# A change to a kernel

A Trainium2 kernel in raw Bass. Each change is traced through the code before it is run; then its result is given, and at the end why.

## The inputs

The reference program's inputs, by name, type and shape:

~~~text
L0_attn_a_x: float32 [4, 2048, 512]
L0_attn_a_Wq: float32 [512, 1024]
L0_attn_a_Wk: float32 [512, 1024]
L0_attn_a_Wv: float32 [512, 1024]
L0_attn_a_Wo: float32 [1024, 512]
L0_attn_a_bo: float32 [512]
L0_attn_b_q_w: float32 [512, 512]
L0_attn_b_k_w: float32 [512, 512]
L0_attn_b_v_w: float32 [512, 512]
L0_attn_b_Wq: float32 [16, 16, 32]
L0_attn_b_Wk: float32 [16, 16, 32]
L0_attn_b_g_w: float32 [256, 512]
L0_attn_b_g_b: float32 [256]
L0_attn_b_base_decay_logits: float32 [16, 16]
L0_attn_b_out_w: float32 [512, 512]
L0_attn_b_out_b: float32 [512]
L0_attn_b_ln_g: float32 [512]
L0_attn_b_ln_b: float32 [512]
L0_ffn_rhs: float32 [512, 512]
~~~

## The kernel

This version passes the check below. Parts that the changes do not touch are left out, as marked.

~~~python
from contextlib import ExitStack
import numpy as np
import concourse.bass as bass
from concourse import mybir
F32 = mybir.dt.float32
F16 = mybir.dt.float16
BF16 = mybir.dt.bfloat16
U32 = mybir.dt.uint32
ALU = mybir.AluOpType
ACT = mybir.ActivationFunctionType
AX_X = mybir.AxisListType.X
ABSMAX = bass.bass_isa.ReduceOp.absmax
P = 128
BATCH, SEQ, D = 4, 2048, 512
KD = D // P
T = 256
C = T // P
TILES = BATCH * SEQ // T
PER_SEQ = SEQ // T
HA, DA = 16, 64
PAIRS = HA // 2
VA = DA + 1
GROUPS = [(0, 1, 2), (3, 4, 5), (6, 7)]
INNER_A = HA * DA
KA = INNER_A // P
EPS_A = 0.001
HB, DB, R = 16, 32, 16
BB = HB * DB // P
HPB = HB // BB
MID = 64
LN_EPS = 1e-5
INT8_MAX = 127.0
MAGIC = 1.5 * 2.0 ** 23
PREPARE = ([("norm_a", c) for c in range(C)] + [("xT_a", c) for c in range(C)]
           + [("v_a", c, g) for c in range(C) for g in range(2)])
FINISH = [(n, 1, c) for c in range(C) for n in ("norm_f", "qT_f", "mm_f")]
BODY = [("norm_f", 1, 0), ("qk_a", 0), ("norm_f", 1, 1), ("qk_a", 1), ("qk_a", 2), ("qT_f", 1, 0), ("qk_a", 3),
        ("mm_f", 1, 0), ("bias_a", 0), ("qk_a", 4), ("qT_f", 1, 1), ("qk_a", 5), ("mm_f", 1, 1), ("bias_a", 1),
        ("qk_a", 6), ("kt_a", 0, 0), ("qk_a", 7),
        ("s_a", 0, 0, 0), ("s_a", 0, 0, 1), ("kt_a", 0, 1), ("s_a", 0, 1, 0), ("s_a", 0, 1, 1),
        ("o_a", 0, 0), ("s_a", 0, 2, 0), ("s_a", 0, 2, 1), ("u_a", 0, 0), ("o_a", 0, 1), ("u_a", 0, 1),
        ("o_a", 0, 2), ("u_a", 0, 2),
        ("kt_a", 1, 0), ("s_a", 1, 0, 0), ("s_a", 1, 0, 1), ("kt_a", 1, 1), ("aT_a", 0, 0), ("aT_a", 0, 1),
        ("s_a", 1, 1, 0), ("s_a", 1, 1, 1), ("wo_a", 0), ("norm_f", 0, 0),
        ("o_a", 1, 0), ("s_a", 1, 2, 0), ("s_a", 1, 2, 1), ("u_a", 1, 0), ("o_a", 1, 1), ("u_a", 1, 1),
        ("qT_f", 0, 0), ("o_a", 1, 2), ("mm_f", 0, 0), ("u_a", 1, 2), ("keep_a",),
        ("norm_b", 0), ("aT_a", 1, 0), ("aT_a", 1, 1), ("norm_a", 0), ("xT_b", 0), ("norm_a", 1),
        ("wo_a", 1), ("norm_f", 0, 1),
        ("xT_a", 0), ("xT_a", 1), ("v_b", 0), ("v_a", 0, 0), ("qT_f", 0, 1), ("v_a", 0, 1), ("mm_f", 0, 1),
        ("norm_b", 1), ("v_a", 1, 0), ("g_b", 0), ("v_a", 1, 1), ("xT_b", 1),
        ("q_b", 0), ("q_b", 1), ("qr_b", 0), ("k_b", 0), ("qr_b", 1), ("k_b", 1), ("g_b", 1), ("kr_b", 0),
        ("v_b", 1), ("kT_b", 0), ("kr_b", 1), ("s_b", 0, 0), ("s_b", 0, 1), ("s_b", 0, 2), ("s_b", 0, 3),
        ("kT_b", 1), ("y_b", 0, 0), ("y_b", 0, 1), ("u_b", 0),
        ("s_b", 1, 0), ("s_b", 1, 1), ("s_b", 1, 2), ("s_b", 1, 3), ("out_b", 0), ("norm_o", 0),
        ("y_b", 1, 0), ("y_b", 1, 1), ("u_b", 1), ("out_b", 1), ("norm_o", 1)]
FIRST = [s for s in BODY if s not in FINISH]
LAST = [s for s in BODY if s not in PREPARE]
NO_BANK = ("norm_a", "norm_f", "norm_b", "norm_o", "keep_a", "bias_a")
BANKS = 8
SETUP_UNITS = 25
def units(order):
    return [s for s in order if s[0] not in NO_BANK]
USES = len(units(BODY)) // BANKS
assert len(units(BODY)) % BANKS == 0
LEAD = [(PREPARE, -1, SETUP_UNITS), (FIRST, 0, SETUP_UNITS + len(units(PREPARE)))]
LOOP_UNITS = LEAD[1][2] + len(units(FIRST))
TAIL = [(LAST, TILES - 1, LOOP_UNITS + (TILES - 2) * len(units(BODY)))]
TAIL.append((FINISH, TILES, TAIL[0][2] + len(units(LAST))))
def hybrid_kernel(nc, x, Wq, Wk, Wv, Wo, bo, q_w, k_w, v_w, Wqr, Wkr, g_w, g_b, logits, out_w, out_b, ln_g, ln_b,
                  rhs, tables, out):
    ctx = ExitStack()
    with ctx:
        def sb(name, shape, dt=F32):
            return ctx.enter_context(nc.sbuf_tensor(name, shape, dt))
        def sem(name):
            return ctx.enter_context(nc.semaphore(name))
        wa = {n: (sb(f"w{n}_hi", [P, KD, INNER_A], F16), sb(f"w{n}_lo", [P, KD, INNER_A], F16)) for n in "qkv"}
        wo = (sb("wo_hi", [P, KA, D], F16), sb("wo_lo", [P, KA, D], F16))
        wb = {n: (sb(f"wb{n}_hi", [P, KD, D], F16), sb(f"wb{n}_lo", [P, KD, D], F16)) for n in "qkv"}
        wg = (sb("wg_hi", [P, KD, HB * R], F16), sb("wg_lo", [P, KD, HB * R], F16))
        wout = sb("wout", [P, KD, D])
        rhs_q = sb("rhs_q", [P, KD, D], BF16)
        rankq = sb("rankq", [P, 2, BB, P])
# ... lines 84 to 86 left out
        SQ, SK, SV, SO, SBQ, SBK, SBV, SBG = range(8)
# ... lines 88 to 130 left out
        state_b = sb("state_b", [P, BB, P])
        recip_d = sb("recip_d", [P, len(GROUPS), 6])
        region = sb("region", [P, 9248])
        def part(at, *shape):
            n = int(np.prod(shape))
            names = "abcd"[:len(shape)]
            return region[:, at:at + n].rearrange(f"p ({' '.join(names)}) -> p {' '.join(names)}",
                                                  **dict(zip(names, shape)))
        def halves(at, *shape):
            n = int(np.prod(shape)) // 2
            return region[:, at:at + n].bitcast(F16).rearrange("p (k t) -> p k t", k=shape[0])
        qk = part(0, PAIRS, 2, T)
        va = part(4096, C, HA, VA)
        ktok = part(6176, INNER_A)
        attn = part(7200, INNER_A)
        aT_hi = halves(8224, KA, P)
        aT_lo = halves(8736, KA, P)
        rot = part(0, 2, 2, BB, T)
        khT = part(0, C, BB, P)
        khat = part(1024, C, HB, DB)
        yT = part(2048, C, BB, P)
        u_tmp = part(3072, BB, P)
        vb = part(6176, C, D)
        gate = part(7200, C, HB * R)
        qh = part(7712, BB, T)
        stage = [region[:, 0:4096], region[:, 4096:8192]]
        pow_d = part(8192, BB, P)
        pow_i = part(8704, BB, P)
        k_decay_t = xin[:, 0, :].rearrange("p (b s) -> p b s", b=BB)
        rank_n = scores[:, :, :].rearrange("p j (b f) -> p j b f", b=BB)
        logit = sb("logit", [P, BB])
        squares_d = sb("squares_d", [P, 8, BB])
        squares_i = sb("squares_i", [P, 8, BB])
        absmax = sb("absmax", [P, 8])
        absall = sb("absall", [P, 8])
        exponent = sb("exponent", [P, 8])
        marks = sb("marks", [P, 16])
        ps = [ctx.enter_context(nc.psum_tensor(f"bank{i}", [P, 512], F32)) for i in range(BANKS)]
        full = [sem(f"bank{i}_full") for i in range(BANKS)]
        empty = [sem(f"bank{i}_empty") for i in range(BANKS)]
        hi_done = {n: sem(f"hi_done_{n}") for n in ("xT_a", "aT_a0", "aT_a1", "xT_b")}
        stat = {n: sem(f"stats_{n}") for n in ("a", "f0", "f1", "b", "o")}
        mv = {n: sem(f"mean_var_{n}") for n in ("a", "f0", "f1", "b", "o")}
# ... lines 174 to 209 left out
        kdec_ready = sem("k_decay_ready")
        wmax = sem("weights_max")
        wmax_all = sem("weights_max_all")
        wscale = sem("weights_scale")
        w_hi = sem("weights_hi")
        kdec_used = sem("k_decay_used")
        rmax = sem("rhs_max")
        rmax_all = sem("rhs_max_all")
        ready = {n: sem(f"setup_done_{n}") for n in ("pool", "act", "dve")}
        def after_setup(eng):
            for n in ready:
                eng.wait_ge(ready[n], 1)
        class Tile:
            def __init__(self, eng, order, t, base, looped=False):
                self.eng, self.unit = eng, {s: base + n for n, s in enumerate(units(order))}
                off = USES if looped else 0
                top = (base + len(self.unit) - 1) // BANKS + 1
                if looped:
                    self.use = {k: eng.snap(t * USES + (k - off)) for k in range(base // BANKS, top + 1)}
                    v = [eng.snap(t * C + j) for j in range(1 - C, 2 * C + 1)]
                    self.dmas = eng.snap(t * 16 + 16)
                    self.next_dmas = eng.snap(t * 16 + 32)
                    self.tiles = eng.snap(t + 1)
                else:
                    self.use = {k: k for k in range(base // BANKS, top + 1)}
                    v = [t * C + j for j in range(1 - C, 2 * C + 1)]
                    self.dmas, self.next_dmas, self.tiles = t * 16 + 16, t * 16 + 32, t + 1
                self.prev, self.chunk, self.next = v[0:C], v[C:2 * C], v[2 * C:3 * C]
                self.first = not looped and t <= 0
                self.final = not looped and t == TILES
            def take(self, *step):
                u = self.unit[step]
                if u >= BANKS:
                    self.eng.wait_ge(empty[u % BANKS], self.use[u // BANKS])
                return ps[u % BANKS], full[u % BANKS]
            def read(self, *step):
                u = self.unit[step]
                self.eng.wait_ge(full[u % BANKS], self.use[u // BANKS + 1])
                return ps[u % BANKS], empty[u % BANKS]
            def done(self, *step):
                u = self.unit[step]
                self.eng.wait_ge(empty[u % BANKS], self.use[u // BANKS + 1])
        def run(eng, steps_of):
            def walk(t, order):
                steps = steps_of(t)
                for name, *at in order:
                    if name in steps:
                        steps[name](*at)
            for order, t, base in LEAD:
                walk(Tile(eng, order, t, base), order)
            with eng.Fori(1, TILES - 1) as it:
                walk(Tile(eng, BODY, it, LOOP_UNITS, True), BODY)
            for order, t, base in TAIL:
                walk(Tile(eng, order, t, base), order)
        NAT = [("q", Wq, SQ), ("k", Wk, SK), ("v", Wv, SV), ("o", Wo, SO)]
        TRN = [("bq", q_w, SBQ), ("bk", k_w, SBK), ("bv", v_w, SBV), ("g", g_w, SBG), ("out", out_w, None)]
        parts = {"q": wa["q"], "k": wa["k"], "v": wa["v"], "o": wo, "bq": wb["q"], "bk": wb["k"], "bv": wb["v"],
                 "g": wg}
        TASKS = NAT + TRN + [("rhs", rhs, None)]
# ... lines 269 to 291 left out
            def load_x(t):
                sp.dma_start(xin[:, :, :], x[t].rearrange("(c p) d -> p c d", p=P)).then_inc(x_loaded, 16)
            def load_table(t):
                sp.dma_start(table[:, :], tables[t]).then_inc(table_loaded, 16)
            def store(t, counts):
                for c in range(C):
                    sp.wait_ge(out_ready, counts[c])
                    sp.dma_start(out[t][c * P:(c + 1) * P, :], ffn[:, c, :]).then_inc(out_free[c], 16)
            def next_loads(t, counts):
                sp.wait_ge(xhat["a"], counts[1])
                sp.wait_ge(xbias, counts[1])
                load_x(t)
                sp.wait_ge(x3_ready, counts[1])
                load_table(t)
# ... lines 306 to 319 left out
        def _(pool):
# ... lines 321 to 346 left out
            pool.partition_all_reduce(xh[:, 1, :], xh[:, 0, :], P, ABSMAX).then_inc(rmax_all, 1)
            pool.wait_ge(s_read, len(TASKS))
            pool.memset(va[:, :, :, DA:VA], 1.0).then_inc(s_pool, 1)
            pool.wait_ge(s_pool, 11)
            pool.memset(half[:, :], -0.5).then_inc(ready["pool"], 1)
            after_setup(pool)
            def steps_of(t):
                def inverse_std(n, c, counts):
                    pool.wait_ge(mv[n], counts[c])
                    pool.tensor_tensor(var_eps[:, c:c + 1], mean_var[:, c, 1:2], eps[:, :], ALU.add)\
                        .then_inc(ve[n], 1)
                    pool.wait_ge(ve[n], counts[c])
                    pool.tensor_tensor(rstd[:, c:c + 1], var_eps[:, c:c + 1], half[:, :], ALU.pow)\
                        .then_inc(rs[n], 1)
                def norm_a(c):
                    inverse_std("a", c, t.next)
                def bias_a(c):
                    if not t.first:
                        pool.wait_ge(out_ready, t.prev[c])
                    pool.wait_ge(x_loaded, t.dmas)
                    pool.tensor_tensor(xw[:, c, :], xin[:, c, :], bo_row[:, :], ALU.add).then_inc(xbias, 1)
                def keep_a():
                    t.done("u_a", 1, 2)
                    pool.wait_ge(table_loaded, t.dmas)
                    for g in range(2):
                        h = slice(g * PAIRS // 2, (g + 1) * PAIRS // 2)
                        pool.tensor_tensor(state_a[:, h, :], state_a[:, h, :],
                                           keep[:, :, None].to_broadcast([P, PAIRS // 2, 2 * VA]), ALU.mult)\
                            .then_inc(kept_a, 1)
                def norm_f(w, c):
                    inverse_std(f"f{w}", c, t.prev if w else t.chunk)
                def mm_f(w, c):
                    t.done("mm_f", w, c)
                    if w == 0:
                        pool.tensor_tensor(xw[:, c, :], xw[:, c, :], xh[:, c, :], ALU.add).then_inc(x2_ready, 1)
                    else:
                        pool.wait_ge(x3_ready, t.prev[c])
                        pool.tensor_tensor(ffn[:, c, :], xw[:, c, :], ffn[:, c, :], ALU.add).then_inc(out_ready, 1)
                def norm_b(c):
                    inverse_std("b", c, t.chunk)
                def xT_b(c):
                    t.read("xT_b", c)
                    pool.tensor_tensor(xh[:, c, :], xh[:, c, :], outb_row[:, :], ALU.add).then_inc(xh_bias, 1)
                def g_b(c):
                    pool.wait_ge(gate_ready, t.chunk[c])
                    pool.tensor_tensor(gate[:, c, :], gate[:, c, :], k_decay[:, :], ALU.mult)\
                        .then_inc(gate_k_ready, 1)
                def qr_b(i):
                    if i == 1:
                        t.read("qr_b", 1)
                        for c in range(C):
                            z = zero[:, :, None].to_broadcast([P, HB, DB - R])
                            pool.tensor_tensor(khat[:, c, :, R:DB], z, z, ALU.add).then_inc(pads_zero, 1)
                def u_b(c):
                    t.done("u_b", c)
                    pool.wait_ge(b_ready, t.chunk[c])
                    pool.tensor_tensor(state_b[:, :, :], state_b[:, :, :], u_tmp, ALU.add).then_inc(b_added, 1)
                    pool.wait_ge(b_added, t.chunk[c])
                    decay = pool.tensor_tensor(state_b[:, :, :], state_b[:, :, :],
# ... lines 406 to 408 left out
                    else:
                        decay.then_inc(b_decayed, 1)
                        pool.wait_ge(b_decayed, t.tiles)
                        pool.tensor_tensor(state_b[:, :, :], state_b[:, :, :],
                                           keep[:, :, None].to_broadcast([P, BB, P]), ALU.mult)\
                            .then_inc(b_ready, 1)
                def norm_o(c):
                    inverse_std("o", c, t.chunk)
                    pool.wait_ge(xhat["o"], t.chunk[c])
                    pool.tensor_tensor(xh[:, c, :], xh[:, c, :], lng_row[:, :], ALU.mult).then_inc(lg_done, 1)
                    pool.wait_ge(lg_done, t.chunk[c])
                    pool.tensor_tensor(xh[:, c, :], xh[:, c, :], lnb_row[:, :], ALU.add).then_inc(lb_done, 1)
                    pool.wait_ge(lb_done, t.chunk[c])
                    pool.tensor_tensor(xw[:, c, :], xw[:, c, :], xh[:, c, :], ALU.add).then_inc(x3_ready, 1)
# ... lines 423 to 426 left out
        def _(pe):
            def transposes(bank, src, n, id_):
                for i in range(n):
                    last = nc.tensor.transpose(bank[:, i * P:(i + 1) * P], src(i), id_)
                return last
            unit = [0]
            def take():
                u = unit[0]
                unit[0] += 1
                if u >= BANKS:
                    pe.wait_ge(empty[u % BANKS], u // BANKS)
                return ps[u % BANKS], full[u % BANKS]
            pe.wait_ge(s_pool, 10)
# ... lines 440 to 457 left out
            def three_pass(o, a, b, first, last):
                nc.tensor.matmul(o, a[0], b[0], start=first, stop=False)
                nc.tensor.matmul(o, a[0], b[1], start=False, stop=False)
                return nc.tensor.matmul(o, a[1], b[0], start=False, stop=last)
            def steps_of(t):
                def x_part(k, s, hi=xT_hi, lo=xT_lo):
                    return hi[:, k, s], lo[:, k, s]
                def xa_part(k, s):
                    return x_part(k, s, xaT_hi, xaT_lo)
                def w_part(w, k, s):
                    return w[0][:, k, s], w[1][:, k, s]
                def tok(c):
                    return slice(c * P, (c + 1) * P)
                def xT_a(c):
                    bank, f = t.take("xT_a", c)
                    pe.wait_ge(xhat["a"], t.next[c])
                    transposes(bank, lambda k: ffn[:, c, k * P:(k + 1) * P], KD, ident[:, :]).then_inc(f, 1)
                def qk_a(m):
                    bank, f = t.take("qk_a", m)
                    for j, n in enumerate("qk"):
                        for k in range(KD):
                            last = three_pass(bank[:, j * T:(j + 1) * T], w_part(wa[n], k, tok(m)),
                                              xa_part(k, slice(0, T)), k == 0, k == KD - 1)
                    last.then_inc(f, 1)
                def v_a(c, g):
                    bank, f = t.take("v_a", c, g)
                    t.done("xT_a", c)
                    for k in range(KD):
                        last = three_pass(bank[:, :], xa_part(k, tok(c)), w_part(wa["v"], k, slice(g * 512, g * 512 + 512)),
                                          k == 0, k == KD - 1)
                    last.then_inc(f, 1)
                def kt_a(c, g):
                    bank, f = t.take("kt_a", c, g)
                    if c == 0:
                        t.done("qk_a", 4 * g + 3)
                    transposes(bank, lambda i: qk[:, 4 * g + i, 1, tok(c)], 4, ident[:, :]).then_inc(f, 1)
                def s_a(c, g, p):
                    bank, f = t.take("s_a", c, g, p)
                    h = slice(64 * p, 64 * p + 64)
                    for i, m in enumerate(GROUPS[g]):
                        last = nc.tensor.matmul(bank[:, i * P:(i + 1) * P], qk[h, m, 1, tok(c)], qk[h, m, 0, tok(c)],
                                                start=True, stop=True)
                    last.then_inc(f, 1)
                def o_a(c, g):
                    bank, f = t.take("o_a", c, g)
                    if c == 0:
                        pe.wait_ge(kept_a, t.chunk[1])
                    else:
                        t.done("u_a", 0, g)
                    for p in range(2):
                        t.done("s_a", c, g, p)
                    for i, m in enumerate(GROUPS[g]):
                        at = i * 2 * VA
                        nc.tensor.matmul(bank[:, at:at + 2 * VA], qk[:, m, 0, tok(c)], state_a[:, m, :],
                                         start=True, stop=False, skip_group_check=True)
                        for p in range(2):
                            last = nc.tensor.matmul(bank[:, at + p * VA:at + (p + 1) * VA],
                                                    scores[:, 2 * (g % 2) + p, i * P:(i + 1) * P],
                                                    va[:, c, 2 * m + p, :], start=False, stop=p == 1,
                                                    skip_group_check=True)
                    last.then_inc(f, 1)
                def u_a(c, g):
                    bank, f = t.take("u_a", c, g)
                    if g == 0:
                        t.done("kt_a", c, 0)
                        t.done("kt_a", c, 1)
                    for i, m in enumerate(GROUPS[g]):
                        last = nc.tensor.matmul(bank[:, i * 2 * VA:(i + 1) * 2 * VA], ktok[:, tok(m)],
                                                va[:, c, 2 * m:2 * m + 2, :].rearrange("p h e -> p (h e)"),
                                                start=True, stop=True)
                    last.then_inc(f, 1)
                def aT_a(c, g):
                    bank, f = t.take("aT_a", c, g)
                    t.done("o_a", c, 1 if g == 0 else 2)
                    transposes(bank, lambda i: attn[:, (4 * g + i) * P:(4 * g + i + 1) * P], 4, ident[:, :])\
                        .then_inc(f, 1)
                def wo_a(c):
                    bank, f = t.take("wo_a", c)
                    for g in range(2):
                        t.done("aT_a", c, g)
                    for k in range(KA):
                        last = three_pass(bank[:, :], (aT_hi[:, k, :], aT_lo[:, k, :]), w_part(wo, k, slice(0, D)),
                                          k == 0, k == KA - 1)
                    last.then_inc(f, 1)
                def qT_f(w, c):
                    bank, f = t.take("qT_f", w, c)
                    pe.wait_ge(quantised[w], (t.prev if w else t.chunk)[c])
                    transposes(bank[:, 0:256].bitcast(BF16), lambda k: xq[:, c, k * P:(k + 1) * P], KD,
                               ident_b[:, :]).then_inc(f, 1)
                def mm_f(w, c):
                    bank, f = t.take("mm_f", w, c)
                    t.done("qT_f", w, c)
                    for k in range(KD):
                        last = nc.tensor.matmul(bank[:, :], xqT[:, k, :], rhs_q[:, k, :], start=k == 0,
                                                stop=k == KD - 1)
                    last.then_inc(f, 1)
                def xT_b(c):
                    bank, f = t.take("xT_b", c)
                    pe.wait_ge(xhat["b"], t.chunk[c])
                    transposes(bank, lambda k: xh[:, c, k * P:(k + 1) * P], KD, ident[:, :]).then_inc(f, 1)
                def qk_b(n, i):
                    bank, f = t.take(f"{n}_b", i)
                    if n == "q" and i == 0:
                        for c in range(C):
                            t.done("xT_b", c)
                    for j in range(2):
                        for k in range(KD):
                            last = three_pass(bank[:, j * T:(j + 1) * T], w_part(wb[n], k, tok(2 * i + j)),
                                              x_part(k, slice(0, T)), k == 0, k == KD - 1)
                    last.then_inc(f, 1)
                def v_b(c):
                    bank, f = t.take("v_b", c)
                    t.done("xT_b", c)
                    for k in range(KD):
                        last = three_pass(bank[:, :], x_part(k, tok(c)), w_part(wb["v"], k, slice(0, D)),
                                          k == 0, k == KD - 1)
                    last.then_inc(f, 1)
                def g_b(c):
                    bank, f = t.take("g_b", c)
                    t.done("xT_b", c)
                    for k in range(KD):
                        last = three_pass(bank[:, 0:HB * R], x_part(k, tok(c)), w_part(wg, k, slice(0, HB * R)),
                                          k == 0, k == KD - 1)
                    last.then_inc(f, 1)
                def kr_b(c):
                    bank, f = t.take("kr_b", c)
                    for i in range(2):
                        t.done("k_b", i)
                    for b in range(BB):
                        for j in range(2):
                            last = nc.tensor.matmul(
                                bank[:, b * 64:(b + 1) * 64], rot[:, 1, j, b, tok(c)],
                                rankk[:, j, b, :],
                                start=j == 0, stop=j == 1)
                    last.then_inc(f, 1)
                def qr_b(i):
                    bank, f = t.take("qr_b", i)
                    t.done("q_b", i)
                    for b in range(2):
                        for j in range(2):
                            last = nc.tensor.matmul(bank[:, b * T:(b + 1) * T], rankq[:, j, 2 * i + b, :],
                                                    rot[:, 0, j, 2 * i + b, :], start=j == 0, stop=j == 1)
                    last.then_inc(f, 1)
                def kT_b(c):
                    bank, f = t.take("kT_b", c)
                    t.done("kr_b", c)
                    pe.wait_ge(pads_zero, t.chunk[c])
                    transposes(bank, lambda b: khat[:, c, HPB * b:HPB * b + HPB, :].rearrange("p h e -> p (h e)"),
                               BB, ident[:, :]).then_inc(f, 1)
                def s_b(c, l):
                    bank, f = t.take("s_b", c, l)
                    if l == 0:
                        t.done("kT_b", c)
                        t.done("qr_b", 0)
                        t.done("qr_b", 1)
                    h = slice(32 * l, 32 * l + 32)
                    for b in range(BB):
                        last = nc.tensor.matmul(bank[:, b * P:(b + 1) * P], khT[h, c, b, :], qh[h, b, tok(c)],
                                                start=True, stop=True)
                    last.then_inc(f, 1)
                def y_b(c, i):
                    bank, f = t.take("y_b", c, i)
                    t.done("v_b", c)
                    pe.wait_ge(b_ready, t.chunk[c])
                    for j in range(2):
                        nc.tensor.matmul(bank[:, j * P:(j + 1) * P], state_b[:, 2 * i + j, :], qh[:, 2 * i + j, tok(c)],
                                         start=j == 0, stop=False, skip_group_check=True)
                    for l in range(HPB):
                        t.done("s_b", c, l)
                        for j in range(2):
                            b = 2 * i + j
                            last = nc.tensor.matmul(bank[l * DB:(l + 1) * DB, j * P:(j + 1) * P],
                                                    vb[:, c, b * P + l * DB:b * P + (l + 1) * DB],
                                                    scores[:, l, b * P:(b + 1) * P], start=False,
                                                    stop=j == 1, skip_group_check=True)
                    last.then_inc(f, 1)
                def u_b(c):
                    bank, f = t.take("u_b", c)
                    for b in range(BB):
                        last = nc.tensor.matmul(bank[:, b * P:(b + 1) * P],
                                                khat[:, c, HPB * b:HPB * b + HPB, :].rearrange("p h e -> p (h e)"),
                                                vb[:, c, b * P:(b + 1) * P], start=True, stop=True)
                    last.then_inc(f, 1)
                def out_b(c):
                    bank, f = t.take("out_b", c)
                    for i in range(2):
                        t.done("y_b", c, i)
                    for k in range(KD):
                        last = nc.tensor.matmul(bank[:, :], yT[:, c, k, :], wout[:, k, :], start=k == 0,
                                                stop=k == KD - 1)
                    last.then_inc(f, 1)
                return dict(xT_a=xT_a, qk_a=qk_a, v_a=v_a, kt_a=kt_a, s_a=s_a, o_a=o_a, u_a=u_a, aT_a=aT_a,
                             wo_a=wo_a, qT_f=qT_f, mm_f=mm_f, xT_b=xT_b, q_b=lambda i: qk_b("q", i),
                             k_b=lambda i: qk_b("k", i), v_b=v_b, g_b=g_b, kr_b=kr_b, qr_b=qr_b, kT_b=kT_b,
                             s_b=s_b, y_b=y_b, u_b=u_b, out_b=out_b)
            run(pe, steps_of)
        @block.scalar
        def _(act):
            act.wait_ge(s_zero, 2)
            act.wait_ge(s_logit, 16 * HPB)
            nc.scalar.activation(squares_i[:, 0, :], logit[:, :], ACT.Exp, scale=-1.0).then_inc(s_exp, 1)
            u = 5
            for n, (name, src, slot) in enumerate(TASKS):
                if slot is None:
                    continue
                act.wait_ge(wscale, slot + 1)
# ... lines 664 to 668 left out
                else:
                    n_out = src.shape[0]
                    for k in range(KD):
                        act.wait_ge(full[u % BANKS], u // BANKS + 1)
                        nc.scalar.activation(parts[name][0][:, k, :], ps[u % BANKS][:, 0:n_out], ACT.Copy, scale=s)\
                            .then_inc(w_hi, 1)
# ... lines 675 to 678 left out
            def steps_of(t):
                def xT(n, c, hi):
                    bank, _ = t.read(n, c)
                    nc.scalar.activation(hi[:, :, c * P:(c + 1) * P], bank[:, :].rearrange("p (k t) -> p k t", k=KD),
                                         ACT.Copy).then_inc(hi_done[n], 1)
                def v_a(c, g):
                    bank, e = t.read("v_a", c, g)
                    nc.scalar.activation(va[:, c, 8 * g:8 * g + 8, 0:DA], bank[:, :].rearrange("p (h e) -> p h e", h=8),
                                         ACT.Copy).then_inc(e, 1)
                def kt_a(c, g):
                    bank, e = t.read("kt_a", c, g)
                    nc.scalar.activation(ktok[:, g * 512:(g + 1) * 512], bank[:, :], ACT.Copy).then_inc(e, 1)
                def aT_a(c, g):
                    bank, _ = t.read("aT_a", c, g)
                    nc.scalar.activation(aT_hi[:, 4 * g:4 * g + 4, :], bank[:, :].rearrange("p (k t) -> p k t", k=4),
                                         ACT.Copy).then_inc(hi_done[f"aT_a{g}"], 1)
                def norm_f(w, c):
                    act.wait_ge(shifted[w], (t.prev if w else t.chunk)[c])
                    nc.scalar.activation(xq[:, c, :], xh[:, c, :], ACT.Copy, bias=-MAGIC).then_inc(quantised[w], 1)
                def qT_f(w, c):
                    bank, e = t.read("qT_f", w, c)
                    nc.scalar.activation(xqT[:, :, :].rearrange("p k t -> p (k t)"), bank[:, 0:256].bitcast(BF16),
                                         ACT.Copy).then_inc(e, 1)
                def v_b(c):
                    bank, e = t.read("v_b", c)
                    nc.scalar.activation(vb[:, c, :], bank[:, :], ACT.Copy, scale=unscale[:, SBV:SBV + 1])\
                        .then_inc(e, 1)
                def g_b(c):
                    t.done("g_b", c)
                    nc.scalar.activation(gate[:, c, :], gate[:, c, :], ACT.Sigmoid).then_inc(gate_ready, 1)
                def kT_b(c):
                    bank, e = t.read("kT_b", c)
                    nc.scalar.activation(khT[:, c, :, :].rearrange("p b s -> p (b s)"), bank[:, :], ACT.Copy)\
                        .then_inc(e, 1)
                def y_b(c, i):
                    bank, e = t.read("y_b", c, i)
                    nc.scalar.activation(yT[:, c, 2 * i:2 * i + 2, :].rearrange("p k t -> p (k t)"), bank[:, 0:2 * P],
                                         ACT.Copy).then_inc(e, 1)
                return dict(xT_a=lambda c: xT("xT_a", c, xaT_hi), v_a=v_a, kt_a=kt_a, aT_a=aT_a, norm_f=norm_f, qT_f=qT_f,
                            xT_b=lambda c: xT("xT_b", c, xT_hi), v_b=v_b, g_b=g_b, kT_b=kT_b, y_b=y_b)
            run(act, steps_of)
        @block.vector
        def _(dve):
            steps_done = [0]
            def link(ins):
                steps_done[0] += 1
                ins.then_inc(s_dve, 1)
                dve.wait_ge(s_dve, steps_done[0])
            def powers_of(table, squares):
                link(nc.vector.memset(table[:, :, 0:1], 1.0))
                for n in range(7):
                    w = 1 << n
                    link(nc.vector.tensor_tensor(table[:, :, w:2 * w], table[:, :, 0:w],
                                                 squares[:, n, :, None].to_broadcast([P, BB, w]), ALU.mult))
                    link(nc.vector.tensor_tensor(squares[:, n + 1, :], squares[:, n, :], squares[:, n, :], ALU.mult))
# ... lines 734 to 762 left out
            for n, (name, src, slot) in enumerate(TASKS):
# ... lines 764 to 793 left out
                else:
                    for k in range(KD):
                        bank, f, e = ps[u % BANKS], full[u % BANKS], empty[u % BANKS]
                        dve.wait_ge(f, u // BANKS + 1)
                        if name == "out":
                            nc.vector.tensor_copy(wout[:, k, :], bank[:, :]).then_inc(e, 1)
                        else:
                            hi += 1
# ... lines 802 to 816 left out
            def steps_of(t):
                def heads(v, n, w):
                    return v.rearrange("p (h w) -> p h w", h=n, w=w)
                def normalise(n, c, src, dst, counts):
                    nc.vector.bn_stats(stats[:, c, :], src).then_inc(stat[n], 1)
                    dve.wait_ge(stat[n], counts[c])
                    nc.vector.tensor_copy(carrier[:, :], eps[:, :])
                    nc.vector.bn_aggr(mean_var[:, c, :], stats[:, c, :]).then_inc(mv[n], 1)
                    dve.wait_ge(mv[n], counts[c])
                    dve.wait_ge(rs[n], counts[c])
                    nc.vector.tensor_scalar(dst, src, mean_var[:, c, 0:1], rstd[:, c:c + 1], ALU.subtract, ALU.mult)\
                        .then_inc(xhat[n], 1)
                def norm_a(c):
                    if c == 0:
                        dve.wait_ge(x_loaded, t.next_dmas)
                    dve.wait_ge(out_free[c], 16 if t.first else t.dmas)
                    normalise("a", c, xin[:, c, :], ffn[:, c, :], t.next)
                def low_part(n, c, hi, lo, counts):
                    bank, e = t.read(n, c)
                    dve.wait_ge(hi_done[n], counts[c])
                    s = slice(c * P, (c + 1) * P)
                    nc.vector.tensor_tensor(lo[:, :, s], heads(bank[:, :], KD, P), hi[:, :, s], ALU.subtract)\
                        .then_inc(e, 1)
                def qk_a(m):
                    bank, e = t.read("qk_a", m)
                    nc.vector.tensor_scalar(qk[:, m, 0, :], bank[:, 0:T], 0.0, eps_q[:, :], ALU.max, ALU.add)
                    nc.vector.tensor_scalar(qk[:, m, 1, :], bank[:, T:2 * T], 0.0, eps_k[:, :], ALU.max, ALU.add)\
                        .then_inc(e, 1)
                def s_a(c, g, p):
                    bank, e = t.read("s_a", c, g, p)
                    n = len(GROUPS[g])
                    nc.vector.tensor_tensor(heads(scores[:, 2 * (g % 2) + p, 0:n * P], n, P),
                                            heads(bank[:, 0:n * P], n, P),
                                            causal[:, None, :].to_broadcast([P, n, P]), ALU.mult).then_inc(e, 1)
                def o_a(c, g):
                    bank, e = t.read("o_a", c, g)
                    n = 2 * len(GROUPS[g])
                    o = heads(bank[:, 0:n * VA], n, VA)
                    nc.vector.reciprocal(recip_d[:, g, 0:n], o[:, :, DA]).then_inc(rd[g], 1)
                    dve.wait_ge(rd[g], t.chunk[c])
                    at = 2 * GROUPS[g][0] * DA
                    nc.vector.tensor_tensor(heads(attn[:, at:at + n * DA], n, DA), o[:, :, 0:DA],
                                            recip_d[:, g, 0:n, None].to_broadcast([P, n, DA]), ALU.mult).then_inc(e, 1)
                def u_a(c, g):
                    bank, e = t.read("u_a", c, g)
                    if c == 0:
                        dve.wait_ge(kept_a, t.chunk[1])
                    else:
                        t.done("u_a", 0, g)
                    n = len(GROUPS[g])
                    m = slice(GROUPS[g][0], GROUPS[g][0] + n)
                    u = heads(bank[:, 0:n * 2 * VA], n, 2 * VA)
                    for p in range(2):
                        h, w = slice(64 * p, 64 * p + 64), slice(p * VA, (p + 1) * VA)
                        last = nc.vector.tensor_tensor(state_a[h, m, w], u[h, :, w], state_a[h, m, w], ALU.add)
                    last.then_inc(e, 1)
                def aT_a(c, g):
                    bank, e = t.read("aT_a", c, g)
                    dve.wait_ge(hi_done[f"aT_a{g}"], t.chunk[c])
                    k = slice(4 * g, 4 * g + 4)
                    nc.vector.tensor_tensor(aT_lo[:, k, :], heads(bank[:, :], 4, P), aT_hi[:, k, :], ALU.subtract)\
                        .then_inc(e, 1)
                def wo_a(c):
                    bank, e = t.read("wo_a", c)
                    dve.wait_ge(xbias, t.chunk[c])
                    nc.vector.scalar_tensor_tensor(xw[:, c, :], bank[:, :], unscale_vo[:, :], xw[:, c, :],
                                                   ALU.mult, ALU.add).then_inc(e, 1)
                def norm_f(w, c):
                    counts = t.prev if w else t.chunk
                    if w == 0:
# ... lines 887 to 900 left out
                    nc.vector.tensor_scalar(xh[:, c, :], xh[:, c, :], inv_scale[:, at], MAGIC, ALU.mult, ALU.add)\
                        .then_inc(shifted[w], 1)
                def mm_f(w, c):
                    bank, e = t.read("mm_f", w, c)
                    to = ffn if w else xh
                    if t.final:
                        dve.wait_ge(out_free[c], 16 * TILES)
                    nc.vector.scalar_tensor_tensor(to[:, c, :], bank[:, :], row_scale[:, c:c + 1], rs_row[:, :],
                                                   ALU.mult, ALU.mult).then_inc(e, 1)
                def norm_b(c):
                    dve.wait_ge(x2_ready, t.chunk[c])
                    normalise("b", c, xw[:, c, :], xh[:, c, :], t.chunk)
                def qk_b(n, i):
                    bank, e = t.read(f"{n}_b", i)
                    if n == "q" and i == 0:
                        dve.wait_ge(table_loaded, t.dmas)
                    b = slice(2 * i, 2 * i + 2)
                    for j, turn in enumerate((cos, sin)):
                        last = nc.vector.tensor_tensor(rot[:, "qk".index(n), j, b, :], heads(bank[:, :], 2, T),
                                                       turn[:, None, :].to_broadcast([P, 2, T]), ALU.mult)
                    last.then_inc(e, 1)
                def g_b(c):
                    bank, e = t.read("g_b", c)
                    nc.vector.scalar_tensor_tensor(gate[:, c, :], bank[:, 0:HB * R], unscale[:, SBG:SBG + 1],
                                                   gb_row[:, :], ALU.mult, ALU.add).then_inc(e, 1)
                def kr_b(c):
                    bank, e = t.read("kr_b", c)
                    dve.wait_ge(gate_k_ready, t.chunk[c])
                    nc.vector.tensor_tensor(khat[:, c, :, 0:R], heads(bank[:, 0:HB * R], HB, R),
                                            heads(gate[:, c, :], HB, R), ALU.mult).then_inc(e, 1)
                def qr_b(i):
                    bank, e = t.read("qr_b", i)
                    b = slice(2 * i, 2 * i + 2)
                    nc.vector.tensor_tensor(qh[:, b, :].rearrange("p b (c t) -> p b c t", c=C),
                                            bank[:, :].rearrange("p (b c t) -> p b c t", b=2, c=C),
                                            q_decay[:, b, None, :].to_broadcast([P, 2, C, P]), ALU.mult)\
                        .then_inc(e, 1)
                def s_b(c, l):
                    bank, e = t.read("s_b", c, l)
                    if c > 0 and l == 0:
                        t.read("y_b", c - 1, 1)
                    nc.vector.tensor_tensor(heads(scores[:, l, :], BB, P), heads(bank[:, :], BB, P),
                                            causal[:, None, :].to_broadcast([P, BB, P]), ALU.mult).then_inc(e, 1)
                def u_b(c):
                    bank, e = t.read("u_b", c)
                    nc.vector.tensor_tensor(u_tmp, heads(bank[:, :], BB, P),
                                            blocks[:, None, :].to_broadcast([P, BB, P]), ALU.mult).then_inc(e, 1)
                def out_b(c):
                    bank, e = t.read("out_b", c)
                    dve.wait_ge(xh_bias, t.chunk[c])
                    nc.vector.tensor_tensor(xh[:, c, :], bank[:, :], xh[:, c, :], ALU.add).then_inc(e, 1)
                def norm_o(c):
                    t.done("out_b", c)
                    normalise("o", c, xh[:, c, :], xh[:, c, :], t.chunk)
# ... lines 955 to 974 left out
_INS = ["L0_attn_a_x", "L0_attn_a_Wq", "L0_attn_a_Wk", "L0_attn_a_Wv", "L0_attn_a_Wo", "L0_attn_a_bo",
# ... lines 976 to 978 left out
def kernel(**inputs):
# ... lines 980 to 983 left out
    for name in _INS:
# ... lines 985 to 988 left out
        args.append(nc.dram_tensor(f"in_{name}", a.shape, mybir.dt.from_np(a.dtype), kind="ExternalInput").ap())
    arrays["in_tables"] = rope_tables()
    args.append(nc.dram_tensor("in_tables", arrays["in_tables"].shape, F32, kind="ExternalInput").ap())
    out = nc.dram_tensor("out_0", (TILES, T, D), F32, kind="ExternalOutput").ap()
# ... lines 993 to 996 left out
~~~

## The check

Each version is built for the chip and then run in the instruction-level simulator with its race detector on. The run must end, and the outputs must be finite and agree with the reference within bounds. A version can fail by a data race, a semaphore race, a deadlock, NaN or inf, wrong values, a read of memory that it has not written, or a refusal by the build. The simulator fills memory that was never written with NaN and refuses most reads of bytes that still belong to an earlier tile.

## Change 1, to the kernel above

~~~diff
--- before.py
+++ after.py
@@ -20,7 +20,7 @@
 HA, DA = 16, 64
 PAIRS = HA // 2
 VA = DA + 1
-GROUPS = [(0, 1, 2), (3, 4, 5), (6, 7)]
+GROUPS = [(5, 6, 7), (2, 3, 4), (0, 1)]
 INNER_A = HA * DA
 KA = INNER_A // P
 EPS_A = 0.001
@@ -31,28 +31,27 @@
 LN_EPS = 1e-5
 INT8_MAX = 127.0
 MAGIC = 1.5 * 2.0 ** 23
+LATE = (5, 6, 7)
 PREPARE = ([("norm_a", c) for c in range(C)] + [("xT_a", c) for c in range(C)]
-           + [("v_a", c, g) for c in range(C) for g in range(2)])
+           + [("v_a", c, g) for c in range(C) for g in range(2)] + [("qk_a", m) for m in LATE])
 FINISH = [(n, 1, c) for c in range(C) for n in ("norm_f", "qT_f", "mm_f")]
-BODY = [("norm_f", 1, 0), ("qk_a", 0), ("norm_f", 1, 1), ("qk_a", 1), ("qk_a", 2), ("qT_f", 1, 0), ("qk_a", 3),
-        ("mm_f", 1, 0), ("bias_a", 0), ("qk_a", 4), ("qT_f", 1, 1), ("qk_a", 5), ("mm_f", 1, 1), ("bias_a", 1),
-        ("qk_a", 6), ("kt_a", 0, 0), ("qk_a", 7),
-        ("s_a", 0, 0, 0), ("s_a", 0, 0, 1), ("kt_a", 0, 1), ("s_a", 0, 1, 0), ("s_a", 0, 1, 1),
-        ("o_a", 0, 0), ("s_a", 0, 2, 0), ("s_a", 0, 2, 1), ("u_a", 0, 0), ("o_a", 0, 1), ("u_a", 0, 1),
-        ("o_a", 0, 2), ("u_a", 0, 2),
-        ("kt_a", 1, 0), ("s_a", 1, 0, 0), ("s_a", 1, 0, 1), ("kt_a", 1, 1), ("aT_a", 0, 0), ("aT_a", 0, 1),
-        ("s_a", 1, 1, 0), ("s_a", 1, 1, 1), ("wo_a", 0), ("norm_f", 0, 0),
-        ("o_a", 1, 0), ("s_a", 1, 2, 0), ("s_a", 1, 2, 1), ("u_a", 1, 0), ("o_a", 1, 1), ("u_a", 1, 1),
-        ("qT_f", 0, 0), ("o_a", 1, 2), ("mm_f", 0, 0), ("u_a", 1, 2), ("keep_a",),
-        ("norm_b", 0), ("aT_a", 1, 0), ("aT_a", 1, 1), ("norm_a", 0), ("xT_b", 0), ("norm_a", 1),
+BODY = [("norm_f", 1, 0), ("qk_a", 4), ("s_a", 0, 0, 0), ("qk_a", 3), ("s_a", 0, 0, 1), ("norm_f", 1, 1), ("qk_a", 2),
+        ("qT_f", 1, 0), ("kt_a", 0, 1), ("s_a", 0, 1, 0), ("qk_a", 1), ("mm_f", 1, 0), ("bias_a", 0), ("s_a", 0, 1, 1),
+        ("o_a", 0, 0), ("qT_f", 1, 1), ("qk_a", 0), ("s_a", 0, 2, 0), ("mm_f", 1, 1), ("bias_a", 1), ("s_a", 0, 2, 1),
+        ("o_a", 0, 1), ("kt_a", 0, 0), ("u_a", 0, 0), ("s_a", 1, 1, 0), ("o_a", 0, 2), ("s_a", 1, 1, 1), ("u_a", 0, 1),
+        ("aT_a", 0, 1), ("u_a", 0, 2), ("s_a", 1, 0, 0), ("aT_a", 0, 0), ("s_a", 1, 0, 1), ("kt_a", 1, 1),
+        ("wo_a", 0), ("norm_f", 0, 0), ("o_a", 1, 0), ("kt_a", 1, 0), ("s_a", 1, 2, 0), ("o_a", 1, 1),
+        ("s_a", 1, 2, 1), ("u_a", 1, 0), ("u_a", 1, 1), ("qT_f", 0, 0), ("o_a", 1, 2), ("mm_f", 0, 0), ("u_a", 1, 2),
+        ("keep_a",),
+        ("norm_b", 0), ("aT_a", 1, 1), ("aT_a", 1, 0), ("norm_a", 0), ("xT_b", 0), ("norm_a", 1),
         ("wo_a", 1), ("norm_f", 0, 1),
         ("xT_a", 0), ("xT_a", 1), ("v_b", 0), ("v_a", 0, 0), ("qT_f", 0, 1), ("v_a", 0, 1), ("mm_f", 0, 1),
-        ("norm_b", 1), ("v_a", 1, 0), ("g_b", 0), ("v_a", 1, 1), ("xT_b", 1),
+        ("norm_b", 1), ("g_b", 0), ("v_a", 1, 0), ("xT_b", 1),
         ("q_b", 0), ("q_b", 1), ("qr_b", 0), ("k_b", 0), ("qr_b", 1), ("k_b", 1), ("g_b", 1), ("kr_b", 0),
-        ("v_b", 1), ("kT_b", 0), ("kr_b", 1), ("s_b", 0, 0), ("s_b", 0, 1), ("s_b", 0, 2), ("s_b", 0, 3),
-        ("kT_b", 1), ("y_b", 0, 0), ("y_b", 0, 1), ("u_b", 0),
-        ("s_b", 1, 0), ("s_b", 1, 1), ("s_b", 1, 2), ("s_b", 1, 3), ("out_b", 0), ("norm_o", 0),
-        ("y_b", 1, 0), ("y_b", 1, 1), ("u_b", 1), ("out_b", 1), ("norm_o", 1)]
+        ("v_b", 1), ("kT_b", 0), ("kr_b", 1), ("s_b", 0, 0), ("qk_a", 5), ("s_b", 0, 1), ("s_b", 0, 2),
+        ("qk_a", 6), ("s_b", 0, 3), ("kT_b", 1), ("y_b", 0, 0), ("y_b", 0, 1), ("u_b", 0),
+        ("s_b", 1, 0), ("v_a", 1, 1), ("s_b", 1, 1), ("qk_a", 7), ("s_b", 1, 2), ("s_b", 1, 3), ("out_b", 0),
+        ("norm_o", 0), ("y_b", 1, 0), ("y_b", 1, 1), ("u_b", 1), ("out_b", 1), ("norm_o", 1)]
 FIRST = [s for s in BODY if s not in FINISH]
 LAST = [s for s in BODY if s not in PREPARE]
 NO_BANK = ("norm_a", "norm_f", "norm_b", "norm_o", "keep_a", "bias_a")
@@ -65,6 +64,9 @@
 LEAD = [(PREPARE, -1, SETUP_UNITS), (FIRST, 0, SETUP_UNITS + len(units(PREPARE)))]
 LOOP_UNITS = LEAD[1][2] + len(units(FIRST))
 TAIL = [(LAST, TILES - 1, LOOP_UNITS + (TILES - 2) * len(units(BODY)))]
+def late_units(order, end):
+    done = units(order)
+    return {("late", m): end - len(done) + done.index(("qk_a", m)) for m in LATE}
 TAIL.append((FINISH, TILES, TAIL[0][2] + len(units(LAST))))
 def hybrid_kernel(nc, x, Wq, Wk, Wv, Wo, bo, q_w, k_w, v_w, Wqr, Wkr, g_w, g_b, logits, out_w, out_b, ln_g, ln_b,
                   rhs, tables, out):
@@ -148,8 +150,8 @@
         rot = part(0, 2, 2, BB, T)
         khT = part(0, C, BB, P)
         khat = part(1024, C, HB, DB)
-        yT = part(2048, C, BB, P)
-        u_tmp = part(3072, BB, P)
+        yT = [part(7200, BB, P), part(2048, BB, P)]
+        u_tmp = part(8736, BB, P)
         vb = part(6176, C, D)
         gate = part(7200, C, HB * R)
         qh = part(7712, BB, T)
@@ -222,23 +224,29 @@
         class Tile:
             def __init__(self, eng, order, t, base, looped=False):
                 self.eng, self.unit = eng, {s: base + n for n, s in enumerate(units(order))}
+                size = len(self.unit)
+                self.taken = {}
+                if order is FIRST:
+                    self.unit.update(late_units(PREPARE, base))
+                elif order is not PREPARE:
+                    self.unit.update(late_units(BODY, base))
                 off = USES if looped else 0
-                top = (base + len(self.unit) - 1) // BANKS + 1
+                bottom, top = min(self.unit.values()) // BANKS, (base + size - 1) // BANKS + 1
                 if looped:
-                    self.use = {k: eng.snap(t * USES + (k - off)) for k in range(base // BANKS, top + 1)}
+                    self.use = {k: eng.snap(t * USES + (k - off)) for k in range(bottom, top + 1)}
                     v = [eng.snap(t * C + j) for j in range(1 - C, 2 * C + 1)]
                     self.dmas = eng.snap(t * 16 + 16)
                     self.next_dmas = eng.snap(t * 16 + 32)
                     self.tiles = eng.snap(t + 1)
                 else:
-                    self.use = {k: k for k in range(base // BANKS, top + 1)}
+                    self.use = {k: k for k in range(bottom, top + 1)}
                     v = [t * C + j for j in range(1 - C, 2 * C + 1)]
                     self.dmas, self.next_dmas, self.tiles = t * 16 + 16, t * 16 + 32, t + 1
                 self.prev, self.chunk, self.next = v[0:C], v[C:2 * C], v[2 * C:3 * C]
                 self.first = not looped and t <= 0
                 self.final = not looped and t == TILES
             def take(self, *step):
-                u = self.unit[step]
+                u = self.taken[self.unit[step] % BANKS] = self.unit[step]
                 if u >= BANKS:
                     self.eng.wait_ge(empty[u % BANKS], self.use[u // BANKS])
                 return ps[u % BANKS], full[u % BANKS]
@@ -248,6 +256,8 @@
                 return ps[u % BANKS], empty[u % BANKS]
             def done(self, *step):
                 u = self.unit[step]
+                if self.taken.get(u % BANKS, u) > u:
+                    return
                 self.eng.wait_ge(empty[u % BANKS], self.use[u // BANKS + 1])
         def run(eng, steps_of):
             def walk(t, order):
@@ -489,10 +499,14 @@
                 def kt_a(c, g):
                     bank, f = t.take("kt_a", c, g)
                     if c == 0:
-                        t.done("qk_a", 4 * g + 3)
+                        t.done("qk_a", 4 * g)
                     transposes(bank, lambda i: qk[:, 4 * g + i, 1, tok(c)], 4, ident[:, :]).then_inc(f, 1)
                 def s_a(c, g, p):
                     bank, f = t.take("s_a", c, g, p)
+                    if c == 0 and g == 0:
+                        t.done("late", LATE[-1])
+                    elif c == 0:
+                        t.done("qk_a", GROUPS[g][0])
                     h = slice(64 * p, 64 * p + 64)
                     for i, m in enumerate(GROUPS[g]):
                         last = nc.tensor.matmul(bank[:, i * P:(i + 1) * P], qk[h, m, 1, tok(c)], qk[h, m, 0, tok(c)],
@@ -518,9 +532,8 @@
                     last.then_inc(f, 1)
                 def u_a(c, g):
                     bank, f = t.take("u_a", c, g)
-                    if g == 0:
-                        t.done("kt_a", c, 0)
-                        t.done("kt_a", c, 1)
+                    if g < 2:
+                        t.done("kt_a", c, 1 - g)
                     for i, m in enumerate(GROUPS[g]):
                         last = nc.tensor.matmul(bank[:, i * 2 * VA:(i + 1) * 2 * VA], ktok[:, tok(m)],
                                                 va[:, c, 2 * m:2 * m + 2, :].rearrange("p h e -> p (h e)"),
@@ -528,7 +541,7 @@
                     last.then_inc(f, 1)
                 def aT_a(c, g):
                     bank, f = t.take("aT_a", c, g)
-                    t.done("o_a", c, 1 if g == 0 else 2)
+                    t.done("o_a", c, 2 - g)
                     transposes(bank, lambda i: attn[:, (4 * g + i) * P:(4 * g + i + 1) * P], 4, ident[:, :])\
                         .then_inc(f, 1)
                 def wo_a(c):
@@ -643,7 +656,7 @@
                     for i in range(2):
                         t.done("y_b", c, i)
                     for k in range(KD):
-                        last = nc.tensor.matmul(bank[:, :], yT[:, c, k, :], wout[:, k, :], start=k == 0,
+                        last = nc.tensor.matmul(bank[:, :], yT[c][:, k, :], wout[:, k, :], start=k == 0,
                                                 stop=k == KD - 1)
                     last.then_inc(f, 1)
                 return dict(xT_a=xT_a, qk_a=qk_a, v_a=v_a, kt_a=kt_a, s_a=s_a, o_a=o_a, u_a=u_a, aT_a=aT_a,
@@ -712,7 +725,7 @@
                         .then_inc(e, 1)
                 def y_b(c, i):
                     bank, e = t.read("y_b", c, i)
-                    nc.scalar.activation(yT[:, c, 2 * i:2 * i + 2, :].rearrange("p k t -> p (k t)"), bank[:, 0:2 * P],
+                    nc.scalar.activation(yT[c][:, 2 * i:2 * i + 2, :].rearrange("p k t -> p (k t)"), bank[:, 0:2 * P],
                                          ACT.Copy).then_inc(e, 1)
                 return dict(xT_a=lambda c: xT("xT_a", c, xaT_hi), v_a=v_a, kt_a=kt_a, aT_a=aT_a, norm_f=norm_f, qT_f=qT_f,
                             xT_b=lambda c: xT("xT_b", c, xT_hi), v_b=v_b, g_b=g_b, kT_b=kT_b, y_b=y_b)
~~~

### Trace

1. Hunks in diff order.
- `GROUPS` becomes (5,6,7),(2,3,4),(0,1).
- `LATE` qk steps join `PREPARE`, and `BODY` is reordered.
- `late_units` adds ("late", m) keys.
- `yT` becomes two pieces, at 7200 and 2048. `u_tmp` moves to 8736.
- `Tile` gains `taken` and `bottom`, and `done` may return early.
- `kt_a`, `s_a`, `u_a` and `aT_a` on the PE get new `done` calls. `out_b` and ACT `y_b` index `yT[c]`.

2. Unit count. The new `BODY` still holds qk 8, qT_f 4, mm_f 4, kt 4, s_a 12, o_a 6, u_a 6, aT 4, wo 2, xT_a 2, v_a 4 and 32 b-side units: 88 = 11·8, so the assertion holds. `PREPARE` has 9 units, at 25..33. `FIRST` has 84, at 34..117, and `LOOP_UNITS` = 118. `LAST` drops xT_a, v_a and late qk, and asks only for keys it has: `kt_a` uses qk 4 and 0, `s_a` uses 2, 0 or "late".

3. Do the late numbers fit each predecessor? In `FIRST`, base 34, late 7 is 33. In the loop qk_a 5 has 19 units after it, giving 98, and qk_a 7 is 110. The first trip follows `FIRST`, not `BODY`, but the dropped `FINISH` steps lie before qk_a 5, so the distance from the end is equal. `LAST` follows a full `BODY`. `FINISH` gets meaningless late numbers but never uses them; they only lower `bottom`. In the loop `bottom` is 98//8 = 12 and `top` 26, so 15 uses are snapped instead of 13. The Trainium skill does not state a register limit.

4. Is the early return in `done` sound? A later unit on the bank was taken with `wait_ge(empty, use[u'//8])`, and u'//8 ≥ u//8+1, the count `done` wants. Loop trip: qk_a 4 is unit 118, bank 6, and takes after late 7 (110, bank 6) has emptied. `done("late", 7)` then returns. In `FIRST`, late 7 (33, bank 1) is waited for with empty[1] ≥ 5. Engines that never call `take` keep the old wait.

5. Are q and k complete before use? DVE evacuates qk in the order 5,6,7 (previous walk), 4,3,2,1,0. `s_a(0,0)` waits for 7, `s_a(0,1)` for 2, `s_a(0,2)` for 0. `kt_a(0,1)` waits for 4, `kt_a(0,0)` for 0. Each is the last of its group in DVE's FIFO, so every member is covered.

6. Late projections read xaT of the next tile. `v_a(0,0)` and `v_a(1,0)` precede qk_a 5, and each runs `t.done("xT_a", c)`. In `PREPARE` all v_a come first. The next overwrite of xaT follows qk_a 0..4 on the PE.

7. Does anything trample late qk? qk[5..7] is floats 2560..4095. rot's k half is 2048..4095, read by kr_b(0) and kr_b(1); both precede qk_a 5 on the PE, and DVE has met `full` of kr_b(1) before writing qk[5]. The Trainium skill's TensorE page states that matmuls complete in program order. khT is 0..1023, khat 1024..2047, yT[1] 2048..2559: no overlap remains. The old yT and u_tmp would have overlapped, and both moved.

8. yT[0] at 7200..7711 is the whole `gate`. Could ACT overwrite gate[1] before DVE reads it? The last gate reader is DVE's kr_b(1). `kT_b(1)` on the PE runs `t.done("kr_b", c)` before y_b(0,0), whose `full` releases ACT. The next attn or gate writes come a tile later, after out_b(0). Closed. yT[1] meets next tile's qk_a 4, issued after out_b(1), with DVE having read out_b(1).

9. u_tmp at 8736..9247 is exactly aT_lo, ending at the region's 9248. u_b(0) is written after DVE met `full` of wo_a(1), the last aT_lo reader. Pool reads u_tmp in u_b(1); may the next tile's aT_a write beneath it? Pool waits for `b_added`, then does norm_o(1), whose `rs["o"]` DVE waits for in that tile. The same chain through norm_o(0) separates DVE's u_b(1) from Pool's u_b(0). Ordered.

10. Scores slots are 2*(g%2)+p. s_a(0,2) follows o_a(0,0); s_a(1,1) follows o_a(0,1); s_a(1,0) follows o_a(0,2); s_a(1,2) follows o_a(1,0). Each DVE write waits for a PE unit behind the reading matmuls, so no slot is overwritten early.

11. ktok and attn. u_a g=0 reads pairs 5..7, covered by kt_a(c,1); g=1 reads 2..4 and adds the wait for kt_a(c,0); g=2 reads 0,1 under that earlier wait. kt_a(1,1) refills pairs 4..7 after u_a(0,0) and u_a(0,1), and kt_a(1,0) after u_a(0,2). aT_a(c,1) needs pairs 4..7, complete at o_a(c,1); aT_a(c,0) needs 0..3, complete at o_a(c,2). `2 - g` gives both. Chunk 1's attn writes follow both aT_a(0,·).

12. State. Each u_a(c,g) follows o_a(c,g) on the PE, o_a(1,g) waits for u_a(0,g), and keep_a waits for u_a(1,2), last on DVE. No order is inverted.

13. `o_a` has no explicit wait for v_a, and v_a(1,1) moved late. The next eight units after it are s_b(1,1), qk_a 7, s_b(1,2), s_b(1,3), out_b(0), y_b(1,0), y_b(1,1), u_b(1). The eighth takes its bank and so waits for ACT's copy, before the next tile. After `PREPARE` the eighth is qk_a 2, before o_a(0,0).

14. Cycles? Every `done` names a step earlier in `BODY`. The normalisation steps keep their relative order on Pool and DVE. mm_f(1,0) still precedes qT_f(1,1), which reuses xqT. Pool's g_b(0) before xT_b(1) keeps the former order. No backward wait appears.

15. Setup: late qk now writes stage[0] in `PREPARE`. Pool runs `after_setup`; DVE's matching lines are left out. xaT and va already followed setup at this point.

16. Weighing: no fault emerged. The riskiest new access is ACT's write of yT[0] over `gate`, closed by `t.done("kr_b", c)` in kT_b(1); next is u_tmp over aT_lo, closed by `rs["o"]`. What remains is hidden setup lines and register use. The forecast is a pass.

Verdict before the run: it passes the check (chance of passing: 86 in 100).

### Result

The version passed the check.

## Why change 1 passed

A near version failed with a data race:

~~~text
RaceCondition: Single-core race (core 0)
READ(region) without proper synchronization with prior op WRITE(region) which is DVE instruction #136, but this READ is only synchronized with DVE instructions through #135.
Prior Instruction I-4038 : DVE TensorScalarPtr wait:S[bank7_full]>=4 out=[dt.float32@region_set+2560:[[9248, 128], [1, 256]]] in=[dt.float32@bank7_set:[[512, 128], [1, 256]], 0, dt.float32@eps_q_set:[[1, 128], [1, 1]]] op0=AluOpType.max reverse0=False op1=AluOpType.add reverse1=False apply_transpose=False is_tensor_scalar_addr=False is_scalar_tensor_tensor=False is_tensor_tensor_scan=False negate_second_output=False 
[cut]
~~~

From that version to this one (the hunks that bear on the fault; 4 others are left out):

~~~diff
--- before.py
+++ after.py
@@ -65,4 +65,7 @@
 LOOP_UNITS = LEAD[1][2] + len(units(FIRST))
 TAIL = [(LAST, TILES - 1, LOOP_UNITS + (TILES - 2) * len(units(BODY)))]
+def late_units(order, end):
+    done = units(order)
+    return {("late", m): end - len(done) + done.index(("qk_a", m)) for m in LATE}
 TAIL.append((FINISH, TILES, TAIL[0][2] + len(units(LAST))))
 def hybrid_kernel(nc, x, Wq, Wk, Wv, Wo, bo, q_w, k_w, v_w, Wqr, Wkr, g_w, g_b, logits, out_w, out_b, ln_g, ln_b,
@@ -222,8 +225,14 @@
             def __init__(self, eng, order, t, base, looped=False):
                 self.eng, self.unit = eng, {s: base + n for n, s in enumerate(units(order))}
+                size = len(self.unit)
+                self.taken = {}
+                if order is FIRST:
+                    self.unit.update(late_units(PREPARE, base))
+                elif order is not PREPARE:
+                    self.unit.update(late_units(BODY, base))
                 off = USES if looped else 0
-                top = (base + len(self.unit) - 1) // BANKS + 1
+                bottom, top = min(self.unit.values()) // BANKS, (base + size - 1) // BANKS + 1
                 if looped:
-                    self.use = {k: eng.snap(t * USES + (k - off)) for k in range(base // BANKS, top + 1)}
+                    self.use = {k: eng.snap(t * USES + (k - off)) for k in range(bottom, top + 1)}
                     v = [eng.snap(t * C + j) for j in range(1 - C, 2 * C + 1)]
                     self.dmas = eng.snap(t * 16 + 16)
@@ -493,5 +504,7 @@
                 def s_a(c, g, p):
                     bank, f = t.take("s_a", c, g, p)
-                    if c == 0 and g > 0:
+                    if c == 0 and g == 0:
+                        t.done("late", LATE[-1])
+                    elif c == 0:
                         t.done("qk_a", GROUPS[g][0])
                     h = slice(64 * p, 64 * p + 64)
~~~

The likeliest place to break was the hand-over from `PREPARE` to `FIRST`. `s_a(0,0,p)` on the PE reads qk pairs 5, 6 and 7, which DVE now writes in the previous walk. Here `t.done("late", LATE[-1])` keeps it right: after `PREPARE`, late 7 is unit 33, bank 1, so the PE waits for empty[1] to reach 5. DVE raises that after the second write of qk[7], behind pairs 5 and 6.

The near version had `if c == 0 and g > 0:`, so group 0 waited for none of them. Its message shows a DVE write at region+2560 (qk[5], q half) after `bank7_full>=4`, which is unit 31, qk_a 5 in `PREPARE`. The reader is cut off; it is likely `s_a(0,0,0)`. In the printed order that step is unit 35, bank 3, and its `take` only waits for unit 27, an ACT copy. The near version's `BODY` is not printed; in the printed one the previous walk's qk_a 7 is unit 110, bank 6, the bank that qk_a 4, unit 118, takes just before s_a(0,0,0), so ring reuse covers it in the loop, by count (not run alone).

The rule: another engine's read needs a semaphore wait that covers the write. It comes from the message, and the Trainium skill's overview says engines synchronise only through semaphores.

The trace in hindsight. The forecast was right. Steps 4 and 5 decided it: unit 33 with empty[1] at 5, the loop's 110 against 118 on bank 6, and DVE's order 5, 6, 7. Step 14 says too much: ACT's `g_b` and Pool's `mm_f` and `u_b` name their own step in `done`, and "late" names a step of the previous walk, but no `done` points forward. Recounted: 88 units, 9 in `PREPARE`, 84 in `FIRST`, late units 98 and 110, uses 12 to 26. Step 16 ranked yT[0] over `gate` as riskiest, while the near version failed on the late qk read that steps 4 and 5 had closed. Step 15 rested on left-out setup lines, and step 3 left the register limit open; the passed check, build and simulator run together, settles both for this check, not for a chip.

To carry over. When a producer step moves into the previous walk of a software pipeline, check its first consumer's wait separately at the lead-in and in the loop, since reuse of a ring bank may order one and not the other.
